# A change to a kernel

A Trainium2 kernel in raw Bass. Each change is traced through the code before it is run; then its result is given, and at the end why.

## The inputs

From the reference program:

~~~python
kernel_name = 'mk_seq_postln_d1_jaxref_r4_f91004'
_drawn_inputs = setup_inputs
def setup_inputs(seed: int=0):
    np.random.seed(seed)
    _w = jnp.asarray
    def _L0_attn_setup():
        import jax, jax.numpy as jnp
        import numpy as np
        B_SZ, L, D, N, R = (2, 512, 512, 128, 128)
        key = jax.random.key(seed)
        ks = jax.random.split(key, 8)
        s = lambda k, shape: jax.random.normal(k, shape, jnp.float32) * 0.02
        return {'x': jax.random.normal(ks[0], (B_SZ, L, D), jnp.float32), 'norm_w': jnp.ones((D,), jnp.float32), 'select_proj_w': s(ks[1], (D, D)), 'select_proj_b': jnp.zeros((D,), jnp.float32), 'select_gate': jnp.ones((D,), jnp.float32), 'x_proj_w': s(ks[2], (R + 2 * N, D)), 'dt_proj_w': s(ks[3], (D, R)), 'dt_proj_b': jnp.zeros((D,), jnp.float32), 'A_log': s(ks[4], (D, N)), 'D_param': jnp.ones((D,), jnp.float32), 'out_proj_w': s(ks[5], (D, D))}
    _L0_attn_in = _L0_attn_setup()
    def _L0_ffn_setup():
        import jax, jax.numpy as jnp
        import numpy as np
        DIM_IN = 512
        DIM_HIDDEN = 2048
        key = jax.random.key(seed)
        k_x, k_g, k_u, k_d = jax.random.split(key, 4)
        s_in = 1.0 / np.sqrt(DIM_IN)
        s_hid = 1.0 / np.sqrt(DIM_HIDDEN)
        x = jax.random.normal(k_x, (4, 512, DIM_IN), dtype=jnp.float32)
        w_gate = jax.random.uniform(k_g, (DIM_HIDDEN, DIM_IN), jnp.float32, -s_in, s_in)
        w_up = jax.random.uniform(k_u, (DIM_HIDDEN, DIM_IN), jnp.float32, -s_in, s_in)
        w_down = jax.random.uniform(k_d, (DIM_IN, DIM_HIDDEN), jnp.float32, -s_hid, s_hid)
        return {'x': x, 'w_gate': w_gate, 'w_up': w_up, 'w_down': w_down}
    _L0_ffn_in = _L0_ffn_setup()
    _d = {'L0_attn_x': _L0_attn_in['x'], 'L0_attn_norm_w': _L0_attn_in['norm_w'], 'L0_attn_select_proj_w': _L0_attn_in['select_proj_w'], 'L0_attn_select_proj_b': _L0_attn_in['select_proj_b'], 'L0_attn_select_gate': _L0_attn_in['select_gate'], 'L0_attn_x_proj_w': _L0_attn_in['x_proj_w'], 'L0_attn_dt_proj_w': _L0_attn_in['dt_proj_w'], 'L0_attn_dt_proj_b': _L0_attn_in['dt_proj_b'], 'L0_attn_A_log': _L0_attn_in['A_log'], 'L0_attn_D_param': _L0_attn_in['D_param'], 'L0_attn_out_proj_w': _L0_attn_in['out_proj_w'], 'L0_ffn_w_gate': _L0_ffn_in['w_gate'], 'L0_ffn_w_up': _L0_ffn_in['w_up'], 'L0_ffn_w_down': _L0_ffn_in['w_down']}
    _x0 = _d['L0_attn_x']
    _d['L0_attn_x'] = jax.random.normal(jax.random.fold_in(jax.random.key(seed), 1), (2, 1024, 512), dtype=_x0.dtype)
    del _x0
    return _d
def setup_inputs(seed=0):
    import zlib
    import numpy as np
    out = dict(_drawn_inputs(seed))
    spreads = {'L0_attn_norm_w': (1.0, 0.2),
     'L0_attn_select_proj_b': (0.0, 0.8),
     'L0_attn_select_gate': (1.0, 0.6),
     'L0_attn_dt_proj_b': (0.0, 0.8),
     'L0_attn_D_param': (1.0, 0.2)}
    factors = {'L0_attn_dt_proj_w': 8.0, 'L0_attn_A_log': 38.692}
    for name, (base, spread) in spreads.items():
        noise = np.random.default_rng([zlib.crc32(name.encode()), seed]).standard_normal(out[name].shape)
        drawn = base * np.exp(spread * noise) if base else spread * noise
        out[name] = jnp.asarray(drawn.astype(out[name].dtype))
    for name, factor in factors.items():
        out[name] = (out[name] * factor).astype(out[name].dtype)
    return out
~~~

## The kernel

This version passes the check below.

~~~python
from contextlib import ExitStack
import concourse.bass as bass
from concourse import mybir
BATCH, SEQ, D, N, R, HID = 2, 1024, 512, 128, 128, 2048
P = 128
KB = D // P
TOK = BATCH * SEQ
TC = 512
CHUNKS = TOK // TC
PER_SEQ = SEQ // TC
HB = HID // P
XP = R + 2 * N
NV = 5
ROW_RING = 4
W_RING = 2
WT = 2 * KB * P
def pool_blocks(n):
    return 1 + (n % 3 == 0)
class Counter:
    def __init__(self, sem):
        self.sem, self.value = sem, 0
def build(nc, xT, vecs, sel_wT, xproj_wT, dt_wT, out_wT, A_log, gu_w, down_w, outT):
    f32 = mybir.dt.float32
    ALU = mybir.AluOpType
    ACT = mybir.ActivationFunctionType
    ctx = ExitStack()
    with ctx:
        def sb(name, shape):
            return ctx.enter_context(nc.sbuf_tensor(name, shape, f32))
        def ps(name, shape):
            return ctx.enter_context(nc.psum_tensor(name, shape, f32))
        ident = sb("ident", [P, P])
        mean_mat = sb("mean_mat", [P, P])
        one = sb("one", [P, 1])
        eps_rms = sb("eps_rms", [P, 1])
        eps_ln = sb("eps_ln", [P, 1])
        vec = sb("vec", [P, NV, KB])
        neg_gate = sb("neg_gate", [P, KB])
        neg_gate_bias = sb("neg_gate_bias", [P, KB])
        A = sb("A", [P, KB, N])
        w_sel = sb("w_sel", [P, KB, D])
        w_xp = sb("w_xp", [P, KB, XP])
        w_dt = sb("w_dt", [P, D])
        w_out = sb("w_out", [P, KB, D])
        carry = sb("carry", [P, N, KB])
        dt = [sb(f"dt{i}", [P, KB, TC]) for i in range(2)]
        u = [sb(f"u{i}", [P, KB, TC]) for i in range(2)]
        b_row = sb("b_row", [P, ROW_RING, TC])
        c_row = sb("c_row", [P, ROW_RING, TC])
        b = [sb(f"b{i}", [P, KB, TC]) for i in range(2)]
        h = [sb(f"h{i}", [P, KB, TC]) for i in range(2)]
        z = [sb(f"z{i}", [P, KB, TC]) for i in range(2)]
        rinv = sb("rinv", [P, TC])
        xp_out = [sb(f"xp_out{i}", [P, TC]) for i in range(2)]
        tmp = [sb(f"tmp{i}", [P, TC]) for i in range(3)]
        v = sb("v", [P, KB, TC])
        gated = sb("gated", [P, HB, TC])
        ymod = gated[:, 0:KB, :]
        w_ring = sb("w_ring", [P, W_RING, WT])
        y_ps = ps("y_ps", [P, KB, TC])
        a_ps = ps("a_ps", [P, 2, TC])
        c_ps = ps("c_ps", [P, TC])
        work = ps("work", [P, TC])
        bc_scratch = nc.dram_tensor("bc_scratch", [CHUNKS, 2, N, TC], f32, kind="Internal").ap()
        queues = {e: [] for e in ("sync", "scalar", "vector", "gpsimd", "tensor")}
        SP, SC, VE, GP, PE = queues.keys()
        waited = {}
        counters = {}
        def counter(name):
            if name not in counters:
                counters[name] = Counter(ctx.enter_context(nc.semaphore(name)))
            return counters[name]
        def wait(engine, *points):
            for point in points:
                if point is None:
                    continue
                c, value = point
                if waited.get((engine, c), 0) < value:
                    waited[engine, c] = value
                    queues[engine].append(lambda e, s=c.sem, n=value: e.wait_ge(s, n))
        def do(engine, name, issue, by=1):
            c = counter(name)
            c.value += by
            queues[engine].append(lambda e: issue(e).then_inc(c.sem, by))
            return c, c.value
        def quiet(engine, issue):
            queues[engine].append(lambda e: issue(e))
        def dma(name, dst, src):
            return do(SP, name, lambda e: e.dma_start(dst, src), 16)
        def act(name, dst, src, func, **kw):
            return do(SC, name, lambda e: e.activation(dst, src, func, **kw))
        def over_blocks(row, blocks=KB):
            return row.unsqueeze(1).to_broadcast([P, blocks, TC])
        quiet(SC, lambda e: e.preload_act_table_set("natural_log_exp_and_others"))
        vec_in = dma("d_vec", vec[:, :, :], vecs)
        alog_in = dma("d_alog", A[:, :, :], A_log.rearrange("(k p) n -> p k n", p=P))
        wsel_in = dma("d_wsel", w_sel[:, :, :], sel_wT.rearrange("(k p) m -> p k m", p=P))
        wxp_in = dma("d_wxp", w_xp[:, :, :], xproj_wT.rearrange("(k p) m -> p k m", p=P))
        wdt_in = dma("d_wdt", w_dt[:, :], dt_wT)
        wout_in = dma("d_wout", w_out[:, :, :], out_wT.rearrange("(k p) m -> p k m", p=P))
        do(VE, "consts", lambda e: e.memset(mean_mat[:, :], 1.0 / D))
        do(VE, "consts", lambda e: e.memset(one[:, :], 1.0))
        do(VE, "consts", lambda e: e.memset(eps_rms[:, :], 1e-6))
        consts = do(VE, "consts", lambda e: e.memset(eps_ln[:, :], 1e-5))
        zeroed = do(GP, "ident", lambda e: e.memset(ident[:, :], 0.0))
        wait(GP, zeroed)
        ident_done = do(GP, "ident", lambda e: e.affine_select(
            out=ident[:, :], in_=ident[:, :], compare_op=ALU.not_equal, fill=1.0, base=0,
            pattern=[[-1, P]], channel_multiplier=1))
        norm_w, sel_b, sel_g, dt_b, d_skip = (vec[:, i, :] for i in range(NV))
        wait(VE, vec_in)
        p = do(VE, "v_small", lambda e: e.tensor_scalar(neg_gate[:, :], sel_g, -1.0, None, ALU.mult))
        wait(VE, p)
        gates = do(VE, "v_small", lambda e: e.tensor_tensor(neg_gate_bias[:, :], neg_gate[:, :], sel_b, ALU.mult))
        wait(SC, alog_in)
        p = act("a_small", A[:, :, :], A[:, :, :], ACT.Exp)
        wait(VE, p)
        A_ready = do(VE, "v_small", lambda e: e.tensor_scalar(A[:, :, :], A[:, :, :], -1.0, None, ALU.mult))
        free = {"work": None, "dt": [None, None], "u": [None, None], "tmp": [None] * 3,
                "xp_out": [None, None], "rinv": None, "gated": None, "v": None,
                "w_ring": [None] * W_RING}
        loaded_tiles = [0]
        def project(parts, first, last):
            if first:
                wait(PE, free["work"])
            for i, (w, x) in enumerate(parts):
                s, t = first and i == 0, last and i == len(parts) - 1
                issue = (lambda e, w=w, x=x, s=s, t=t: e.matmul(work[:, :], w, x, start=s, stop=t))
                if i == len(parts) - 1:
                    return do(PE, "pe_work", issue)
                quiet(PE, issue)
        ready = {}
        def prepare(c):
            U, T = u[c % 2], dt[c % 2]
            free_u, free_dt = free["u"][c % 2], free["dt"][c % 2]
            wait(SP, free_u)
            x_in = dma("d_x", U[:, :, :], xT[:, c * TC:(c + 1) * TC].rearrange("(k p) t -> p k t", p=P))
            yield
            wait(SC, x_in, free_dt)
            sq = act("a_prep", T[:, :, :], U[:, :, :], ACT.Square)
            wait(PE, sq, consts)
            p = project([(mean_mat[:, :], T[:, k, :]) for k in range(KB)], True, True)
            yield
            wait(SC, p, consts, free["rinv"])
            p = free["work"] = act("a_prep", rinv[:, :], work[:, :], ACT.Ln, bias=eps_rms[:, :])
            wait(SC, p)
            r = act("a_prep", rinv[:, :], rinv[:, :], ACT.Exp, scale=-0.5)
            yield
            wait(VE, r, x_in, vec_in)
            for k in range(KB):
                p = do(VE, "v_prep", lambda e, k=k: e.scalar_tensor_tensor(
                    U[:, k, :], U[:, k, :], norm_w[:, k:k + 1], rinv[:, :], ALU.mult, ALU.mult))
            xn = free["rinv"] = p
            yield
            for m in range(KB):
                wait(PE, xn, wsel_in)
                p = project([(w_sel[:, k, m * P:(m + 1) * P], U[:, k, :]) for k in range(KB)], True, True)
                yield
                wait(SC, p, gates)
                e_m = free["work"] = act("a_prep", T[:, m, :], work[:, :], ACT.Exp,
                                         bias=neg_gate_bias[:, m:m + 1], scale=neg_gate[:, m:m + 1])
                wait(VE, e_m)
                p = do(VE, "v_prep", lambda e, m=m: e.tensor_scalar(T[:, m, :], T[:, m, :], 1.0, None, ALU.add))
                wait(VE, p)
                p = do(VE, "v_prep", lambda e, m=m: e.reciprocal(T[:, m, :], T[:, m, :]))
                last_mask = p
            yield
            wait(VE, last_mask)
            xs = do(VE, "v_prep", lambda e: e.tensor_tensor(U[:, :, :], U[:, :, :], T[:, :, :], ALU.mult))
            rows = None
            for m in (1, 2, 0):
                buf = m % 2
                wait(PE, xs, wxp_in)
                p = project([(w_xp[:, k, m * P:(m + 1) * P], U[:, k, :]) for k in range(KB)], True, True)
                yield
                wait(SC, p, free["xp_out"][buf])
                p = free["work"] = act("a_prep", xp_out[buf][:, :], work[:, :], ACT.Copy)
                if m:
                    wait(SP, p)
                    rows = free["xp_out"][buf] = dma(f"d_rows{m}", bc_scratch[c, m - 1, :, :], xp_out[buf][:, :])
                    ready[c, "B" if m == 1 else "C"] = rows
                else:
                    delta = p
            yield
            tv, te, tw = tmp
            for m in range(KB):
                wait(PE, delta, wdt_in)
                p = free["xp_out"][0] = project([(w_dt[:, m * P:(m + 1) * P], xp_out[0][:, :])], True, True)
                yield
                wait(VE, p, free["tmp"][0])
                p = free["work"] = do(VE, "v_prep", lambda e, m=m: e.tensor_scalar(
                    tv[:, :], work[:, :], dt_b[:, m:m + 1], None, ALU.add))
                wait(VE, p, free["tmp"][1])
                p = do(VE, "v_prep", lambda e: e.scalar_tensor_tensor(
                    te[:, :], tv[:, :], -1.0, tv[:, :], ALU.mult, ALU.max))
                wait(SC, p)
                ex = act("a_prep", te[:, :], te[:, :], ACT.Exp, scale=-1.0)
                wait(SC, ex, xs)
                ln = act("a_prep", T[:, m, :], te[:, :], ACT.Ln, bias=one[:, :])
                yield
                wait(VE, ex, free["tmp"][2])
                p = do(VE, "v_prep", lambda e: e.tensor_scalar(tw[:, :], te[:, :], 1.0, 1.0, ALU.add, ALU.subtract))
                wait(VE, p, ln)
                p = do(VE, "v_prep", lambda e: e.tensor_tensor(te[:, :], te[:, :], tw[:, :], ALU.subtract))
                wait(VE, p)
                p = free["tmp"][1] = free["tmp"][2] = do(VE, "v_prep", lambda e, m=m: e.tensor_tensor(
                    T[:, m, :], T[:, m, :], te[:, :], ALU.add))
                wait(VE, p)
                dt_m = free["tmp"][0] = do(VE, "v_prep", lambda e, m=m: e.scalar_tensor_tensor(
                    T[:, m, :], tv[:, :], 0.0, T[:, m, :], ALU.max, ALU.add))
            ready[c, "dt"] = dt_m
            wait(VE, dt_m)
            ready[c, "u"] = do(VE, "v_prep", lambda e: e.tensor_tensor(
                U[:, :, :], U[:, :, :], T[:, :, :], ALU.mult))
            yield
        def load_tile(src):
            slot = loaded_tiles[0] % W_RING
            loaded_tiles[0] += 1
            wait(SP, free["w_ring"][slot])
            return w_ring[:, slot, :], dma(f"d_w{slot}", w_ring[:, slot, :], src), slot
        def layernorm(v_done):
            wait(PE, v_done)
            p = project([(mean_mat[:, :], v[:, k, :]) for k in range(KB)], True, True)
            yield
            wait(VE, p)
            cen = free["work"] = do(VE, "v_fin", lambda e: e.tensor_tensor(
                v[:, :, :], v[:, :, :], over_blocks(work[:, :]), ALU.subtract))
            wait(SC, cen, free["gated"])
            sq = act("a_fin", ymod, v[:, :, :], ACT.Square)
            yield
            wait(PE, sq)
            p = free["gated"] = project([(mean_mat[:, :], ymod[:, k, :]) for k in range(KB)], True, True)
            yield
            wait(SC, p, free["rinv"])
            p = free["work"] = act("a_fin", rinv[:, :], work[:, :], ACT.Ln, bias=eps_ln[:, :])
            wait(SC, p)
            r = act("a_fin", rinv[:, :], rinv[:, :], ACT.Exp, scale=-0.5)
            yield
            wait(VE, r)
            free["rinv"] = free["v_done"] = do(VE, "v_fin", lambda e: e.tensor_tensor(
                v[:, :, :], v[:, :, :], over_blocks(rinv[:, :]), ALU.mult))
        def finish(c, ymod_done):
            for m in range(KB):
                wait(PE, ymod_done, wout_in)
                p = project([(w_out[:, k, m * P:(m + 1) * P], ymod[:, k, :]) for k in range(KB)], True, True)
                if m == KB - 1:
                    free["gated"] = p
                yield
                wait(VE, p)
                v_done = free["work"] = do(VE, "v_fin", lambda e, m=m: e.tensor_tensor(
                    v[:, m, :], v[:, m, :], work[:, :], ALU.add))
            yield from layernorm(v_done)
            x1 = free["v_done"]
            t1 = tmp[0]
            for hb in range(HB):
                tile, w_in, slot = load_tile(gu_w[hb])
                gu = tile.rearrange("p (g k m) -> p g k m", g=2, k=KB)
                wait(PE, x1, w_in)
                p = project([(gu[:, 0, k, :], v[:, k, :]) for k in range(KB)], True, True)
                yield
                wait(SC, p, free["tmp"][0])
                p = act("a_fin", t1[:, :], work[:, :], ACT.Exp, scale=-1.0)
                wait(VE, p)
                p = do(VE, "v_fin", lambda e: e.tensor_scalar(t1[:, :], t1[:, :], 1.0, None, ALU.add))
                wait(VE, p)
                p = do(VE, "v_fin", lambda e: e.reciprocal(t1[:, :], t1[:, :]))
                wait(VE, p)
                silu = free["work"] = do(VE, "v_fin", lambda e: e.tensor_tensor(
                    t1[:, :], t1[:, :], work[:, :], ALU.mult))
                p = free["w_ring"][slot] = project([(gu[:, 1, k, :], v[:, k, :]) for k in range(KB)], True, True)
                yield
                wait(VE, p, silu, free["gated"])
                hid = free["work"] = free["tmp"][0] = do(VE, "v_fin", lambda e, hb=hb: e.tensor_tensor(
                    gated[:, hb, :], t1[:, :], work[:, :], ALU.mult))
            half = HB // 2
            for m in range(KB):
                for part in range(2):
                    tile, w_in, slot = load_tile(down_w[m, part])
                    dn = tile.rearrange("p (b m) -> p b m", b=half)
                    wait(PE, w_in, hid)
                    for q in range(2):
                        lo = q * half // 2
                        p = project([(dn[:, j, :], gated[:, part * half + j, :]) for j in range(lo, lo + half // 2)],
                                    part == 0 and q == 0, part == 1 and q == 1)
                        yield
                    free["w_ring"][slot] = p
                wait(VE, p)
                v_done = free["work"] = do(VE, "v_fin", lambda e, m=m: e.tensor_tensor(
                    v[:, m, :], v[:, m, :], work[:, :], ALU.add))
            free["gated"] = p
            yield from layernorm(v_done)
            wait(SP, free["v_done"])
            free["v"] = dma("d_out", outT[:, c * TC:(c + 1) * TC].rearrange("(k p) t -> p k t", p=P), v[:, :, :])
            yield
        steps = {}
        prev_y_read = [None]
        def at(i, name):
            return steps.get((i, name))
        def z_vector(c, n, i):
            first = pool_blocks(n)
            wait(VE, at(i, "c_ps"), at(i, "scan3"), at(i - 2, "y"))
            steps[i, "z_ve"] = do(VE, "z_ve", lambda e: e.tensor_tensor(
                z[i % 2][:, first:KB, :], h[i % 2][:, first:KB, :], over_blocks(c_ps[:, :], KB - first), ALU.mult))
            if (c + 1) % PER_SEQ:
                steps[i, "carry"] = do(VE, "carry", lambda e: e.tensor_copy(carry[:, n, :], h[i % 2][:, :, TC - 1]))
        def z_gpsimd(n, i):
            blocks = pool_blocks(n)
            wait(GP, at(i, "c_row"), at(i, f"scan{blocks - 1}"), at(i - 2, "y"))
            row = c_row[:, i % ROW_RING, :]
            steps[i, "z_gp"] = do(GP, "z_gp", lambda e: e.tensor_tensor(
                z[i % 2][:, 0:blocks, :], h[i % 2][:, 0:blocks, :], over_blocks(row, blocks), ALU.mult))
        def y_sum(n, i):
            wait(PE, at(i, "z_ve"), at(i, "z_gp"), ident_done)
            if n == 0:
                wait(PE, prev_y_read[0])
            for k in range(KB):
                issue = (lambda e, k=k: e.matmul(y_ps[:, k, :], ident[:, :], z[i % 2][:, k, :],
                                                 start=(n == 0), stop=(n == N - 1)))
                if k == KB - 1:
                    steps[i, "y"] = do(PE, "y", issue)
                else:
                    quiet(PE, issue)
        def scan_step(c, n):
            i = c * N + n
            slot = i % ROW_RING
            wait(SP, at(i - ROW_RING, "b"), ready[c, "B"])
            steps[i, "b_row"] = dma(f"d_b{slot}", b_row[:, slot, :], bc_scratch[c, 0, n, :].partition_broadcast(P))
            wait(SP, at(i - ROW_RING, "z_gp"), at(i - ROW_RING, "c_ps"), ready[c, "C"])
            steps[i, "c_row"] = dma(f"d_c{slot}", c_row[:, slot, :], bc_scratch[c, 1, n, :].partition_broadcast(P))
            wait(GP, at(i, "b_row"), ready[c, "u"], at(i - 2, "scan3"))
            steps[i, "b"] = do(GP, "b", lambda e: e.tensor_tensor(
                b[i % 2][:, :, :], u[c % 2][:, :, :], over_blocks(b_row[:, slot, :]), ALU.mult))
            if n:
                z_gpsimd(n - 1, i - 1)
            wait(SC, ready[c, "dt"], A_ready)
            wait(VE, at(i, "b"), at(i - 2, "z_gp"))
            for k in range(KB):
                wait(SC, at(i if k >= 2 else i - 1, f"scan{(k - 2) % KB}"))
                steps[i, f"a{k}"] = act("a", a_ps[:, k % 2, :], dt[c % 2][:, k, :], ACT.Exp, scale=A[:, k, n:n + 1])
                if c % PER_SEQ:
                    wait(VE, at(i - N, "carry"))
                    start = carry[:, n, k:k + 1]
                else:
                    start = 0.0
                wait(VE, at(i, f"a{k}"))
                steps[i, f"scan{k}"] = do(VE, "scan", lambda e, k=k, start=start: e.tensor_tensor_scan(
                    h[i % 2][:, k, :], a_ps[:, k % 2, :], b[i % 2][:, k, :], start, ALU.mult, ALU.add))
                if k == 0 and n:
                    z_vector(c, n - 1, i - 1)
            wait(SC, at(i, "c_row"), at(i - 1, "z_ve"))
            steps[i, "c_ps"] = act("c_ps", c_ps[:, :], c_row[:, slot, :], ACT.Copy)
            if n:
                y_sum(n - 1, i - 1)
        def run(piece):
            return next(piece, "done") != "done"
        for _ in prepare(0):
            pass
        finishing = []
        for c in range(CHUNKS):
            def background():
                if finishing:
                    yield from finish(c - 1, finishing.pop())
                if c + 1 < CHUNKS:
                    yield from prepare(c + 1)
            piece = background()
            for n in range(N):
                scan_step(c, n)
                run(piece)
            last = c * N + N - 1
            z_vector(c, N - 1, last)
            z_gpsimd(N - 1, last)
            y_sum(N - 1, last)
            free["u"][c % 2] = steps[last, "b"]
            free["dt"][c % 2] = steps[last, "a3"]
            while run(piece):
                pass
            wait(SP, free["v"])
            x_again = dma("d_xv", v[:, :, :], xT[:, c * TC:(c + 1) * TC].rearrange("(k p) t -> p k t", p=P))
            wait(VE, x_again, steps[last, "y"], free["gated"])
            for k in range(KB):
                ymod_done = do(VE, "v_fin", lambda e, k=k: e.scalar_tensor_tensor(
                    ymod[:, k, :], v[:, k, :], d_skip[:, k:k + 1], y_ps[:, k, :], ALU.mult, ALU.add))
            prev_y_read[0] = ymod_done
            finishing.append(ymod_done)
        for _ in finish(CHUNKS - 1, finishing.pop()):
            pass
        wait(SP, free["v"])
        block = ctx.enter_context(nc.Block())
        for name in queues:
            def body(e, name=name):
                for issue in queues[name]:
                    issue(e)
            {"sync": block.sync, "scalar": block.scalar, "vector": block.vector,
             "gpsimd": block.gpsimd, "tensor": block.tensor}[name](body)
def kernel(L0_attn_x, L0_attn_norm_w, L0_attn_select_proj_w, L0_attn_select_proj_b, L0_attn_select_gate,
           L0_attn_x_proj_w, L0_attn_dt_proj_w, L0_attn_dt_proj_b, L0_attn_A_log, L0_attn_D_param,
           L0_attn_out_proj_w, L0_ffn_w_gate, L0_ffn_w_up, L0_ffn_w_down):
    import numpy as np
    import concourse.bacc as bacc
    from concourse.bass_utils import run_bass_kernel_spmd
    def T(w):
        return np.ascontiguousarray(np.asarray(w).T)
    vecs = np.stack([np.asarray(a).reshape(KB, P).T for a in
                     (L0_attn_norm_w, L0_attn_select_proj_b, L0_attn_select_gate, L0_attn_dt_proj_b,
                      L0_attn_D_param)], axis=1)
    gate, up = (np.asarray(w).reshape(HB, P, KB, P).transpose(0, 3, 2, 1) for w in (L0_ffn_w_gate, L0_ffn_w_up))
    gu = np.stack([gate, up], axis=2).reshape(HB, P, WT)
    down = np.asarray(L0_ffn_w_down).reshape(KB, P, 2, HB // 2, P).transpose(0, 2, 4, 3, 1).reshape(KB, 2, P, WT)
    arrays = {
        "xT": T(np.asarray(L0_attn_x).reshape(TOK, D)),
        "vecs": vecs,
        "sel_wT": T(L0_attn_select_proj_w),
        "xproj_wT": T(L0_attn_x_proj_w),
        "dt_wT": T(L0_attn_dt_proj_w),
        "out_wT": T(L0_attn_out_proj_w),
        "A_log": np.asarray(L0_attn_A_log),
        "gu_w": gu,
        "down_w": down,
    }
    arrays = {f"in_{k}": np.ascontiguousarray(a) for k, a in arrays.items()}
    nc = bacc.Bacc("TRN2", target_bir_lowering=False, num_devices=1)
    args = [nc.dram_tensor(k, a.shape, mybir.dt.from_np(a.dtype), kind="ExternalInput").ap()
            for k, a in arrays.items()]
    out = nc.dram_tensor("outT", (D, TOK), mybir.dt.float32, kind="ExternalOutput").ap()
    build(nc, *args, out)
    r = run_bass_kernel_spmd(nc, [arrays], core_ids=[0])
    return np.ascontiguousarray(r.results[0]["outT"].T).reshape(BATCH, SEQ, D)
~~~

## The check

Each version is built for the chip and then run in the instruction-level simulator with its race detector on. The run must end, and the outputs must be finite and agree with the reference within bounds. A version can fail by a data race, a semaphore race, a deadlock, NaN or inf, wrong values, a read of memory that it has not written, or a refusal by the build. The simulator fills memory that was never written with NaN and refuses most reads of bytes that still belong to an earlier tile.

## Change 1, to the kernel above

~~~diff
--- before.py
+++ after.py
@@ -11,7 +11,8 @@
 HB = HID // P
 XP = R + 2 * N
 NV = 5
-ROW_RING = 4
+ROW_RING = 3
+Z_RING = 3
 W_RING = 2
 WT = 2 * KB * P
 def pool_blocks(n):
@@ -35,8 +36,7 @@
         eps_rms = sb("eps_rms", [P, 1])
         eps_ln = sb("eps_ln", [P, 1])
         vec = sb("vec", [P, NV, KB])
-        neg_gate = sb("neg_gate", [P, KB])
-        neg_gate_bias = sb("neg_gate_bias", [P, KB])
+        gate_bias = sb("gate_bias", [P, KB])
         A = sb("A", [P, KB, N])
         w_sel = sb("w_sel", [P, KB, D])
         w_xp = sb("w_xp", [P, KB, XP])
@@ -49,10 +49,12 @@
         c_row = sb("c_row", [P, ROW_RING, TC])
         b = [sb(f"b{i}", [P, KB, TC]) for i in range(2)]
         h = [sb(f"h{i}", [P, KB, TC]) for i in range(2)]
-        z = [sb(f"z{i}", [P, KB, TC]) for i in range(2)]
-        rinv = sb("rinv", [P, TC])
+        z = [sb(f"z{i}", [P, KB, TC]) for i in range(Z_RING)]
+        row_tmp = sb("row_tmp", [P, TC])
         xp_out = [sb(f"xp_out{i}", [P, TC]) for i in range(2)]
-        tmp = [sb(f"tmp{i}", [P, TC]) for i in range(3)]
+        t_exp = sb("t_exp", [P, TC])
+        t_one = sb("t_one", [P, TC])
+        t_gate = sb("t_gate", [P, TC])
         v = sb("v", [P, KB, TC])
         gated = sb("gated", [P, HB, TC])
         ymod = gated[:, 0:KB, :]
@@ -109,218 +111,283 @@
             pattern=[[-1, P]], channel_multiplier=1))
         norm_w, sel_b, sel_g, dt_b, d_skip = (vec[:, i, :] for i in range(NV))
         wait(VE, vec_in)
-        p = do(VE, "v_small", lambda e: e.tensor_scalar(neg_gate[:, :], sel_g, -1.0, None, ALU.mult))
-        wait(VE, p)
-        gates = do(VE, "v_small", lambda e: e.tensor_tensor(neg_gate_bias[:, :], neg_gate[:, :], sel_b, ALU.mult))
+        gates = do(VE, "v_small", lambda e: e.tensor_tensor(gate_bias[:, :], sel_g, sel_b, ALU.mult))
         wait(SC, alog_in)
         p = act("a_small", A[:, :, :], A[:, :, :], ACT.Exp)
         wait(VE, p)
         A_ready = do(VE, "v_small", lambda e: e.tensor_scalar(A[:, :, :], A[:, :, :], -1.0, None, ALU.mult))
-        free = {"work": None, "dt": [None, None], "u": [None, None], "tmp": [None] * 3,
-                "xp_out": [None, None], "rinv": None, "gated": None, "v": None,
+        free = {"dt": [None, None], "u": [None, None], "xp_out": [None, None], "row_tmp": None,
+                "t_exp": None, "t_one": None, "t_gate": None, "gated": None, "v": None,
                 "w_ring": [None] * W_RING}
         loaded_tiles = [0]
-        def project(parts, first, last):
-            if first:
-                wait(PE, free["work"])
+        banks = [work[:, :]] + [y_ps[:, k, :] for k in range(KB)]
+        bank_free = [None] * len(banks)
+        usable = [len(banks)]
+        taken = [0]
+        def take_bank():
+            index = taken[0] % usable[0]
+            taken[0] += 1
+            wait(PE, bank_free[index])
+            return index
+        def project(parts, index, first=True, last=True):
             for i, (w, x) in enumerate(parts):
                 s, t = first and i == 0, last and i == len(parts) - 1
-                issue = (lambda e, w=w, x=x, s=s, t=t: e.matmul(work[:, :], w, x, start=s, stop=t))
+                issue = (lambda e, w=w, x=x, s=s, t=t: e.matmul(banks[index], w, x, start=s, stop=t))
                 if i == len(parts) - 1:
                     return do(PE, "pe_work", issue)
                 quiet(PE, issue)
+        def blocks_of(x):
+            return [x[:, k, :] for k in range(x.shape[1])]
+        def exp_and_log(src, exp_dst, log_dst, src_ready, log_free, **affine):
+            wait(SC, src_ready)
+            read = act("a_back", exp_dst, src, ACT.Abs, **affine)
+            wait(SC, read)
+            e_done = act("a_back", exp_dst, exp_dst, ACT.Exp, scale=-1.0)
+            wait(SC, e_done, log_free, consts)
+            log_done = act("a_back", log_dst, exp_dst, ACT.Ln, bias=one[:, :])
+            return read, e_done, log_done
+        def inverse_root(index, p, eps):
+            wait(SC, p, consts, free["row_tmp"])
+            p = act("a_back", row_tmp[:, :], banks[index], ACT.Ln, bias=eps[:, :])
+            wait(SC, p)
+            p = free["row_tmp"] = act("a_back", banks[index], row_tmp[:, :], ACT.Exp, scale=-0.5)
+            return p
         ready = {}
         def prepare(c):
             U, T = u[c % 2], dt[c % 2]
-            free_u, free_dt = free["u"][c % 2], free["dt"][c % 2]
-            wait(SP, free_u)
+            wait(SP, free["u"][c % 2])
             x_in = dma("d_x", U[:, :, :], xT[:, c * TC:(c + 1) * TC].rearrange("(k p) t -> p k t", p=P))
             yield
-            wait(SC, x_in, free_dt)
-            sq = act("a_prep", T[:, :, :], U[:, :, :], ACT.Square)
+            yield
+            wait(SC, x_in, free["dt"][c % 2])
+            for k in range(KB):
+                sq = act("a_back", T[:, k, :], U[:, k, :], ACT.Square)
+                if k % 2:
+                    yield
+            index = take_bank()
             wait(PE, sq, consts)
-            p = project([(mean_mat[:, :], T[:, k, :]) for k in range(KB)], True, True)
-            yield
-            wait(SC, p, consts, free["rinv"])
-            p = free["work"] = act("a_prep", rinv[:, :], work[:, :], ACT.Ln, bias=eps_rms[:, :])
-            wait(SC, p)
-            r = act("a_prep", rinv[:, :], rinv[:, :], ACT.Exp, scale=-0.5)
-            yield
-            wait(VE, r, x_in, vec_in)
-            for k in range(KB):
-                p = do(VE, "v_prep", lambda e, k=k: e.scalar_tensor_tensor(
-                    U[:, k, :], U[:, k, :], norm_w[:, k:k + 1], rinv[:, :], ALU.mult, ALU.mult))
-            xn = free["rinv"] = p
-            yield
+            p = project([(mean_mat[:, :], x) for x in blocks_of(T)], index)
+            yield
+            yield
+            root = inverse_root(index, p, eps_rms)
+            yield
+            wait(VE, root, x_in, vec_in)
+            for k in range(KB):
+                xn = do(VE, "v_back", lambda e, k=k, index=index: e.scalar_tensor_tensor(
+                    U[:, k, :], U[:, k, :], norm_w[:, k:k + 1], banks[index], ALU.mult, ALU.mult))
+                if k % 2:
+                    yield
+            bank_free[index] = xn
             for m in range(KB):
+                index = take_bank()
                 wait(PE, xn, wsel_in)
-                p = project([(w_sel[:, k, m * P:(m + 1) * P], U[:, k, :]) for k in range(KB)], True, True)
+                p = project([(w_sel[:, k, m * P:(m + 1) * P], U[:, k, :]) for k in range(KB)], index)
+                yield
                 yield
                 wait(SC, p, gates)
-                e_m = free["work"] = act("a_prep", T[:, m, :], work[:, :], ACT.Exp,
-                                         bias=neg_gate_bias[:, m:m + 1], scale=neg_gate[:, m:m + 1])
-                wait(VE, e_m)
-                p = do(VE, "v_prep", lambda e, m=m: e.tensor_scalar(T[:, m, :], T[:, m, :], 1.0, None, ALU.add))
-                wait(VE, p)
-                p = do(VE, "v_prep", lambda e, m=m: e.reciprocal(T[:, m, :], T[:, m, :]))
-                last_mask = p
-            yield
-            wait(VE, last_mask)
-            xs = do(VE, "v_prep", lambda e: e.tensor_tensor(U[:, :, :], U[:, :, :], T[:, :, :], ALU.mult))
-            rows = None
+                s_done = act("a_back", banks[index], banks[index], ACT.Identity,
+                             bias=gate_bias[:, m:m + 1], scale=sel_g[:, m:m + 1])
+                wait(SC, free["t_exp"])
+                _, _, ln = exp_and_log(banks[index], t_exp[:, :], t_exp[:, :], s_done, None)
+                yield
+                wait(VE, ln)
+                p = free["t_exp"] = bank_free[index] = do(VE, "v_back", lambda e, m=m, index=index: e.scalar_tensor_tensor(
+                    T[:, m, :], banks[index], 0.0, t_exp[:, :], ALU.min, ALU.subtract))
+            yield
+            for m in range(KB):
+                index = taken[0] % usable[0]
+                taken[0] += 1
+                wait(SC, p, bank_free[index])
+                mask = act("a_back", banks[index], T[:, m, :], ACT.Exp)
+                yield
+                wait(VE, mask)
+                xs = bank_free[index] = do(VE, "v_back", lambda e, m=m, index=index: e.tensor_tensor(
+                    U[:, m, :], U[:, m, :], banks[index], ALU.mult))
             for m in (1, 2, 0):
                 buf = m % 2
+                index = take_bank()
                 wait(PE, xs, wxp_in)
-                p = project([(w_xp[:, k, m * P:(m + 1) * P], U[:, k, :]) for k in range(KB)], True, True)
+                p = project([(w_xp[:, k, m * P:(m + 1) * P], U[:, k, :]) for k in range(KB)], index)
+                yield
                 yield
                 wait(SC, p, free["xp_out"][buf])
-                p = free["work"] = act("a_prep", xp_out[buf][:, :], work[:, :], ACT.Copy)
+                p = bank_free[index] = act("a_back", xp_out[buf][:, :], banks[index], ACT.Copy)
                 if m:
                     wait(SP, p)
-                    rows = free["xp_out"][buf] = dma(f"d_rows{m}", bc_scratch[c, m - 1, :, :], xp_out[buf][:, :])
-                    ready[c, "B" if m == 1 else "C"] = rows
+                    ready[c, "B" if m == 1 else "C"] = free["xp_out"][buf] = \
+                        dma(f"d_rows{m}", bc_scratch[c, m - 1, :, :], xp_out[buf][:, :])
                 else:
                     delta = p
-            yield
-            tv, te, tw = tmp
             for m in range(KB):
+                index = take_bank()
                 wait(PE, delta, wdt_in)
-                p = free["xp_out"][0] = project([(w_dt[:, m * P:(m + 1) * P], xp_out[0][:, :])], True, True)
-                yield
-                wait(VE, p, free["tmp"][0])
-                p = free["work"] = do(VE, "v_prep", lambda e, m=m: e.tensor_scalar(
-                    tv[:, :], work[:, :], dt_b[:, m:m + 1], None, ALU.add))
-                wait(VE, p, free["tmp"][1])
-                p = do(VE, "v_prep", lambda e: e.scalar_tensor_tensor(
-                    te[:, :], tv[:, :], -1.0, tv[:, :], ALU.mult, ALU.max))
+                p = free["xp_out"][0] = project([(w_dt[:, m * P:(m + 1) * P], xp_out[0][:, :])], index)
+                yield
                 wait(SC, p)
-                ex = act("a_prep", te[:, :], te[:, :], ACT.Exp, scale=-1.0)
-                wait(SC, ex, xs)
-                ln = act("a_prep", T[:, m, :], te[:, :], ACT.Ln, bias=one[:, :])
-                yield
-                wait(VE, ex, free["tmp"][2])
-                p = do(VE, "v_prep", lambda e: e.tensor_scalar(tw[:, :], te[:, :], 1.0, 1.0, ALU.add, ALU.subtract))
-                wait(VE, p, ln)
-                p = do(VE, "v_prep", lambda e: e.tensor_tensor(te[:, :], te[:, :], tw[:, :], ALU.subtract))
+                s_done = act("a_back", banks[index], banks[index], ACT.Identity, bias=dt_b[:, m:m + 1])
+                wait(SC, free["t_exp"])
+                _, ex, ln = exp_and_log(banks[index], t_exp[:, :], T[:, m, :], s_done, xs)
+                yield
+                wait(GP, ex, free["t_one"])
+                p = do(GP, "g_back", lambda e: e.tensor_scalar(t_one[:, :], t_exp[:, :], 1.0, 1.0, ALU.add, ALU.subtract))
+                wait(GP, p)
+                p = do(GP, "g_back", lambda e: e.tensor_tensor(t_exp[:, :], t_exp[:, :], t_one[:, :], ALU.subtract))
+                wait(GP, p, ln)
+                log1p = free["t_one"] = free["t_exp"] = do(GP, "g_back", lambda e, m=m: e.tensor_tensor(
+                    T[:, m, :], T[:, m, :], t_exp[:, :], ALU.add))
+                yield
+                yield
+                wait(VE, log1p, s_done)
+                dt_m = do(VE, "v_back", lambda e, m=m, index=index: e.scalar_tensor_tensor(
+                    T[:, m, :], banks[index], 0.0, T[:, m, :], ALU.max, ALU.add))
+                yield
+                wait(SC, dt_m)
+                p = act("a_back", banks[index], T[:, m, :], ACT.Copy)
+                yield
                 wait(VE, p)
-                p = free["tmp"][1] = free["tmp"][2] = do(VE, "v_prep", lambda e, m=m: e.tensor_tensor(
-                    T[:, m, :], T[:, m, :], te[:, :], ALU.add))
-                wait(VE, p)
-                dt_m = free["tmp"][0] = do(VE, "v_prep", lambda e, m=m: e.scalar_tensor_tensor(
-                    T[:, m, :], tv[:, :], 0.0, T[:, m, :], ALU.max, ALU.add))
-            ready[c, "dt"] = dt_m
-            wait(VE, dt_m)
-            ready[c, "u"] = do(VE, "v_prep", lambda e: e.tensor_tensor(
-                U[:, :, :], U[:, :, :], T[:, :, :], ALU.mult))
-            yield
+                u_m = bank_free[index] = do(VE, "v_back", lambda e, m=m, index=index: e.tensor_tensor(
+                    U[:, m, :], U[:, m, :], banks[index], ALU.mult))
+            ready[c, "dt"], ready[c, "u"] = dt_m, u_m
         def load_tile(src):
             slot = loaded_tiles[0] % W_RING
             loaded_tiles[0] += 1
             wait(SP, free["w_ring"][slot])
             return w_ring[:, slot, :], dma(f"d_w{slot}", w_ring[:, slot, :], src), slot
         def layernorm(v_done):
+            index = take_bank()
             wait(PE, v_done)
-            p = project([(mean_mat[:, :], v[:, k, :]) for k in range(KB)], True, True)
+            p = project([(mean_mat[:, :], x) for x in blocks_of(v)], index)
+            yield
             yield
             wait(VE, p)
-            cen = free["work"] = do(VE, "v_fin", lambda e: e.tensor_tensor(
-                v[:, :, :], v[:, :, :], over_blocks(work[:, :]), ALU.subtract))
+            for k in range(KB):
+                cen = do(VE, "v_back", lambda e, k=k, index=index: e.tensor_tensor(
+                    v[:, k, :], v[:, k, :], banks[index], ALU.subtract))
+                if k % 2:
+                    yield
+            bank_free[index] = cen
             wait(SC, cen, free["gated"])
-            sq = act("a_fin", ymod, v[:, :, :], ACT.Square)
-            yield
+            for k in range(KB):
+                sq = act("a_back", ymod[:, k, :], v[:, k, :], ACT.Square)
+                if k % 2:
+                    yield
+            index = take_bank()
             wait(PE, sq)
-            p = free["gated"] = project([(mean_mat[:, :], ymod[:, k, :]) for k in range(KB)], True, True)
-            yield
-            wait(SC, p, free["rinv"])
-            p = free["work"] = act("a_fin", rinv[:, :], work[:, :], ACT.Ln, bias=eps_ln[:, :])
-            wait(SC, p)
-            r = act("a_fin", rinv[:, :], rinv[:, :], ACT.Exp, scale=-0.5)
-            yield
-            wait(VE, r)
-            free["rinv"] = free["v_done"] = do(VE, "v_fin", lambda e: e.tensor_tensor(
-                v[:, :, :], v[:, :, :], over_blocks(rinv[:, :]), ALU.mult))
-        def finish(c, ymod_done):
+            p = free["gated"] = project([(mean_mat[:, :], x) for x in blocks_of(ymod)], index)
+            yield
+            yield
+            root = inverse_root(index, p, eps_ln)
+            yield
+            wait(VE, root)
+            for k in range(KB):
+                bank_free[index] = free["v_done"] = do(VE, "v_back", lambda e, k=k, index=index: e.tensor_tensor(
+                    v[:, k, :], v[:, k, :], banks[index], ALU.mult))
+                if k % 2:
+                    yield
+        def finish(c):
+            wait(VE, x_again[c], steps[c * N + N - 1, "y"], free["gated"])
+            for k in range(KB):
+                ymod_done = do(VE, "v_back", lambda e, k=k: e.scalar_tensor_tensor(
+                    ymod[:, k, :], v[:, k, :], d_skip[:, k:k + 1], y_ps[:, k, :], ALU.mult, ALU.add))
+            y_read[0] = ymod_done
+            if c == CHUNKS - 1:
+                usable[0] = len(banks)
+                bank_free[1:] = [ymod_done] * KB
+            yield
             for m in range(KB):
+                index = take_bank()
                 wait(PE, ymod_done, wout_in)
-                p = project([(w_out[:, k, m * P:(m + 1) * P], ymod[:, k, :]) for k in range(KB)], True, True)
-                if m == KB - 1:
-                    free["gated"] = p
+                p = project([(w_out[:, k, m * P:(m + 1) * P], ymod[:, k, :]) for k in range(KB)], index)
+                free["gated"] = p
+                yield
                 yield
                 wait(VE, p)
-                v_done = free["work"] = do(VE, "v_fin", lambda e, m=m: e.tensor_tensor(
-                    v[:, m, :], v[:, m, :], work[:, :], ALU.add))
+                v_done = bank_free[index] = do(VE, "v_back", lambda e, m=m, index=index: e.tensor_tensor(
+                    v[:, m, :], v[:, m, :], banks[index], ALU.add))
             yield from layernorm(v_done)
             x1 = free["v_done"]
-            t1 = tmp[0]
             for hb in range(HB):
                 tile, w_in, slot = load_tile(gu_w[hb])
                 gu = tile.rearrange("p (g k m) -> p g k m", g=2, k=KB)
+                g = take_bank()
                 wait(PE, x1, w_in)
-                p = project([(gu[:, 0, k, :], v[:, k, :]) for k in range(KB)], True, True)
-                yield
-                wait(SC, p, free["tmp"][0])
-                p = act("a_fin", t1[:, :], work[:, :], ACT.Exp, scale=-1.0)
-                wait(VE, p)
-                p = do(VE, "v_fin", lambda e: e.tensor_scalar(t1[:, :], t1[:, :], 1.0, None, ALU.add))
-                wait(VE, p)
-                p = do(VE, "v_fin", lambda e: e.reciprocal(t1[:, :], t1[:, :]))
-                wait(VE, p)
-                silu = free["work"] = do(VE, "v_fin", lambda e: e.tensor_tensor(
-                    t1[:, :], t1[:, :], work[:, :], ALU.mult))
-                p = free["w_ring"][slot] = project([(gu[:, 1, k, :], v[:, k, :]) for k in range(KB)], True, True)
+                p = project([(gu[:, 0, k, :], v[:, k, :]) for k in range(KB)], g)
+                yield
+                yield
+                wait(SC, free["t_exp"])
+                _, _, ln = exp_and_log(banks[g], t_exp[:, :], t_exp[:, :], p, None)
+                yield
+                wait(SC, free["t_gate"])
+                g_copy = act("a_back", t_gate[:, :], banks[g], ACT.Copy)
+                wait(VE, ln)
+                log_sig = do(VE, "v_back", lambda e, g=g: e.scalar_tensor_tensor(
+                    t_exp[:, :], banks[g], 0.0, t_exp[:, :], ALU.min, ALU.subtract))
+                yield
+                wait(SC, log_sig)
+                sig = free["t_exp"] = act("a_back", banks[g], t_exp[:, :], ACT.Exp)
+                yield
+                wait(VE, sig, g_copy)
+                silu = bank_free[g] = do(VE, "v_back", lambda e, g=g: e.tensor_tensor(
+                    t_gate[:, :], t_gate[:, :], banks[g], ALU.mult))
+                up = take_bank()
+                p = free["w_ring"][slot] = project([(gu[:, 1, k, :], v[:, k, :]) for k in range(KB)], up)
+                yield
                 yield
                 wait(VE, p, silu, free["gated"])
-                hid = free["work"] = free["tmp"][0] = do(VE, "v_fin", lambda e, hb=hb: e.tensor_tensor(
-                    gated[:, hb, :], t1[:, :], work[:, :], ALU.mult))
-            half = HB // 2
+                hid = bank_free[up] = free["t_gate"] = do(VE, "v_back", lambda e, hb=hb, up=up: e.tensor_tensor(
+                    gated[:, hb, :], t_gate[:, :], banks[up], ALU.mult))
+            half, quarter = HB // 2, HB // 4
             for m in range(KB):
+                index = take_bank()
                 for part in range(2):
                     tile, w_in, slot = load_tile(down_w[m, part])
                     dn = tile.rearrange("p (b m) -> p b m", b=half)
                     wait(PE, w_in, hid)
                     for q in range(2):
-                        lo = q * half // 2
-                        p = project([(dn[:, j, :], gated[:, part * half + j, :]) for j in range(lo, lo + half // 2)],
-                                    part == 0 and q == 0, part == 1 and q == 1)
+                        p = project([(dn[:, j, :], gated[:, part * half + j, :])
+                                     for j in range(q * quarter, (q + 1) * quarter)],
+                                    index, first=(part == 0 and q == 0), last=(part == 1 and q == 1))
+                        yield
                         yield
                     free["w_ring"][slot] = p
                 wait(VE, p)
-                v_done = free["work"] = do(VE, "v_fin", lambda e, m=m: e.tensor_tensor(
-                    v[:, m, :], v[:, m, :], work[:, :], ALU.add))
+                v_done = bank_free[index] = do(VE, "v_back", lambda e, m=m, index=index: e.tensor_tensor(
+                    v[:, m, :], v[:, m, :], banks[index], ALU.add))
             free["gated"] = p
             yield from layernorm(v_done)
             wait(SP, free["v_done"])
             free["v"] = dma("d_out", outT[:, c * TC:(c + 1) * TC].rearrange("(k p) t -> p k t", p=P), v[:, :, :])
-            yield
         steps = {}
-        prev_y_read = [None]
+        x_again, y_read = {}, [None]
         def at(i, name):
             return steps.get((i, name))
         def z_vector(c, n, i):
             first = pool_blocks(n)
-            wait(VE, at(i, "c_ps"), at(i, "scan3"), at(i - 2, "y"))
+            wait(VE, at(i, "c_ps"), at(i, "scan3"), at(i - Z_RING, "y"))
             steps[i, "z_ve"] = do(VE, "z_ve", lambda e: e.tensor_tensor(
-                z[i % 2][:, first:KB, :], h[i % 2][:, first:KB, :], over_blocks(c_ps[:, :], KB - first), ALU.mult))
+                z[i % Z_RING][:, first:KB, :], h[i % 2][:, first:KB, :], over_blocks(c_ps[:, :], KB - first), ALU.mult))
+        def keep_state(c, n, i):
             if (c + 1) % PER_SEQ:
-                steps[i, "carry"] = do(VE, "carry", lambda e: e.tensor_copy(carry[:, n, :], h[i % 2][:, :, TC - 1]))
+                wait(SC, at(i, "scan3"))
+                steps[i, "carry"] = act("carry", carry[:, n, :], h[i % 2][:, :, TC - 1], ACT.Copy)
         def z_gpsimd(n, i):
             blocks = pool_blocks(n)
-            wait(GP, at(i, "c_row"), at(i, f"scan{blocks - 1}"), at(i - 2, "y"))
+            wait(GP, at(i, "c_row"), at(i, f"scan{blocks - 1}"), at(i - Z_RING, "y"))
             row = c_row[:, i % ROW_RING, :]
             steps[i, "z_gp"] = do(GP, "z_gp", lambda e: e.tensor_tensor(
-                z[i % 2][:, 0:blocks, :], h[i % 2][:, 0:blocks, :], over_blocks(row, blocks), ALU.mult))
+                z[i % Z_RING][:, 0:blocks, :], h[i % 2][:, 0:blocks, :], over_blocks(row, blocks), ALU.mult))
         def y_sum(n, i):
             wait(PE, at(i, "z_ve"), at(i, "z_gp"), ident_done)
             if n == 0:
-                wait(PE, prev_y_read[0])
-            for k in range(KB):
-                issue = (lambda e, k=k: e.matmul(y_ps[:, k, :], ident[:, :], z[i % 2][:, k, :],
+                wait(PE, y_read[0], *bank_free[1:])
+            for k in range(KB):
+                issue = (lambda e, k=k: e.matmul(y_ps[:, k, :], ident[:, :], z[i % Z_RING][:, k, :],
                                                  start=(n == 0), stop=(n == N - 1)))
                 if k == KB - 1:
                     steps[i, "y"] = do(PE, "y", issue)
                 else:
                     quiet(PE, issue)
-        def scan_step(c, n):
+        def scan_step(c, n, piece):
             i = c * N + n
             slot = i % ROW_RING
             wait(SP, at(i - ROW_RING, "b"), ready[c, "B"])
@@ -333,7 +400,7 @@
             if n:
                 z_gpsimd(n - 1, i - 1)
             wait(SC, ready[c, "dt"], A_ready)
-            wait(VE, at(i, "b"), at(i - 2, "z_gp"))
+            wait(VE, at(i, "b"), at(i - 2, "z_gp"), at(i - 2, "carry"))
             for k in range(KB):
                 wait(SC, at(i if k >= 2 else i - 1, f"scan{(k - 2) % KB}"))
                 steps[i, f"a{k}"] = act("a", a_ps[:, k % 2, :], dt[c % 2][:, k, :], ACT.Exp, scale=A[:, k, n:n + 1])
@@ -347,42 +414,43 @@
                     h[i % 2][:, k, :], a_ps[:, k % 2, :], b[i % 2][:, k, :], start, ALU.mult, ALU.add))
                 if k == 0 and n:
                     z_vector(c, n - 1, i - 1)
+                    y_sum(n - 1, i - 1)
+                if k == 1:
+                    if n:
+                        keep_state(c, n - 1, i - 1)
+                    run(piece)
+                if k == 2:
+                    run(piece)
             wait(SC, at(i, "c_row"), at(i - 1, "z_ve"))
             steps[i, "c_ps"] = act("c_ps", c_ps[:, :], c_row[:, slot, :], ACT.Copy)
-            if n:
-                y_sum(n - 1, i - 1)
         def run(piece):
             return next(piece, "done") != "done"
         for _ in prepare(0):
             pass
-        finishing = []
+        usable[0] = 1
         for c in range(CHUNKS):
             def background():
-                if finishing:
-                    yield from finish(c - 1, finishing.pop())
+                if c:
+                    yield from finish(c - 1)
                 if c + 1 < CHUNKS:
                     yield from prepare(c + 1)
             piece = background()
             for n in range(N):
-                scan_step(c, n)
-                run(piece)
+                scan_step(c, n, piece)
+            rest = 0
+            while run(piece):
+                rest += 1
+            print("chunk", c, "rest", rest)
             last = c * N + N - 1
             z_vector(c, N - 1, last)
             z_gpsimd(N - 1, last)
             y_sum(N - 1, last)
+            keep_state(c, N - 1, last)
             free["u"][c % 2] = steps[last, "b"]
             free["dt"][c % 2] = steps[last, "a3"]
-            while run(piece):
-                pass
             wait(SP, free["v"])
-            x_again = dma("d_xv", v[:, :, :], xT[:, c * TC:(c + 1) * TC].rearrange("(k p) t -> p k t", p=P))
-            wait(VE, x_again, steps[last, "y"], free["gated"])
-            for k in range(KB):
-                ymod_done = do(VE, "v_fin", lambda e, k=k: e.scalar_tensor_tensor(
-                    ymod[:, k, :], v[:, k, :], d_skip[:, k:k + 1], y_ps[:, k, :], ALU.mult, ALU.add))
-            prev_y_read[0] = ymod_done
-            finishing.append(ymod_done)
-        for _ in finish(CHUNKS - 1, finishing.pop()):
+            x_again[c] = dma("d_xv", v[:, :, :], xT[:, c * TC:(c + 1) * TC].rearrange("(k p) t -> p k t", p=P))
+        for _ in finish(CHUNKS - 1):
             pass
         wait(SP, free["v"])
         block = ctx.enter_context(nc.Block())
~~~

### Trace

1. The diff, hunk by hunk.
 - `ROW_RING` 4→3, new `Z_RING = 3`: `b_row`, `c_row`, `z`, semaphores `d_b{slot}`/`d_c{slot}`.
 - `neg_gate*` become `gate_bias`; `rinv` becomes `row_tmp`; `tmp` becomes `t_exp`, `t_one`, `t_gate`.
 - `project` takes a bank from `banks` (work plus four y_ps banks); `bank_free`, `usable`, `taken` are new.
 - `exp_and_log`, `inverse_root` are new; `prepare`, `layernorm`, `finish` are rewritten, with `a_back`, `v_back`, `g_back`.
 - `carry` moves to ScalarE in `keep_state`; the final y_ps read moves into `finish`; `y_sum` moves to k == 0.
 - `scan_step` runs background twice; the drain precedes the last z; a print is added.

2. Space. The old large tensors add to 189,440 bytes per partition, plus about 120 in small ones. The rows lose 2×2048, z gains 8192, and the other renamed tensors keep their size: about 193,650 bytes. The Trainium skill puts usable SBUF near 208 KiB (212,992), so it fits. PSUM stays 4+2+1+1 = 8 banks.

3. Does a ring of three lose a reader? Step i=3 reuses slot 0 and waits `at(0,"b")` for b_row, and `z_gp`, `c_ps` of 0 for c_row. z_gp(0) was created in step 1, so no wait is None. Step 130 (chunk 1, n=2) waits on step 127, whose z_gp was created after the loop of chunk 0. For z, z(i-1) at step i waits y(i-4); at step 4, z(3) in slot 0 waits y(0), created in step 1. The DMA counters are per slot, and slot reuse follows consumption of the previous increment. Closed.

4. Does moving carry leave h unprotected? `keep_state` waits scan3, copies `h[i % 2][:, :, TC - 1]`, and the scan now waits `at(i - 2, "carry")`. At step 2 that is carry(0), created in step 1 at k == 1. At step 129 it is carry(127), created after the loop. Chunk 1 reads `carry` behind `at(i - N, "carry")`. Chunk 2 overwrites it only after a chunk 2 scan3, later on VectorE than the chunk 1 reads. Closed.

5. Can y_ps be overwritten before it is read? `finish(c)` runs first in step 0 of chunk c+1 at k == 1, setting `y_read[0]`. The new accumulation opens at step 1, k == 0, with `wait(PE, y_read[0], *bank_free[1:])`. So `y_read` is set first. prepare(0) uses all five banks, and each body stores `bank_free[index]` before the index comes round. In the last finish, `bank_free[1:] = [ymod_done] * KB` covers the reuse. Closed.

6. Could a cycle form? Every wait names an already created point and each queue keeps creation order, including y(i-1) ahead of background matmuls and the drain ahead of z(last). The lowest unfinished instruction always has its inputs. No deadlock.

7. prepare, dt part, bank `index`: PE writes; ScalarE Identity in place (`s_done`); Abs waits it; Exp, Ln follow. GpSimd touches only t_one, t_exp, T, all SBUF. VectorE's max waits `log1p`, which waits `ln`, after Abs. The Copy into the bank waits dt_m, and `u_m` waits the Copy. T is overwritten by Ln behind `xs`, the last of four, itself behind the last mask. Each engine's turn in the bank is ordered.

8. prepare, gating part: `min(s,0) - ln(1+exp(-|s|))` is log sigmoid, as intended; the STT waits `ln`, and the next PE write waits `bank_free[index]`. The mask waits `p` for m=3, covering all four T blocks and all w_sel reads of U. x_in waits the last `b`. t_exp passes through `free["t_exp"]` to the GpSimd readers. Closed. No VectorE instruction takes two PSUM tensor inputs.

9. layernorm and inverse_root: the Ln reads the bank, the Exp waits it and writes the bank, and VectorE waits `root`. ymod is released through `free["gated"]`. v reaches d_out after the last `v_done`. Closed.

10. The FFN gate, hb=0, bank g=0 in chunk 1. ScalarE order: Abs reads `banks[g]`, Exp, Ln (`ln`), then `g_copy = act("a_back", t_gate[:, :], banks[g], ACT.Copy)`. VectorE: `wait(VE, ln)`, then log_sig with input `banks[g]`. Is log_sig held behind g_copy? Its value is `ln`, one below g_copy on `a_back`, so it is not. Nor does g_copy wait for log_sig: its own wait is `free["t_gate"]`, from hb=1 on the previous hid. Both start as Ln ends and each streams 512 columns out of the same 2 KiB bank on all 128 partitions.

11. Two reads carry no value dependence, so does it matter? The Trainium skill (PSUM) says two different engines on one bank and quadrant collide, ScalarE read with VectorE read included, the error being raised and the readers mostly getting wrong data. The next lines do not cure it: `wait(SC, log_sig)` orders the later Exp, and `wait(VE, sig, g_copy)` orders silu, both after the pair. Every other bank handoff in steps 7 to 9 has a wait between engines; this one alone has none, 16 times per chunk.

12. The rest of this block: silu waits g_copy, so t_gate is filled first. The up matmul with one usable bank waits `bank_free[0]` = silu. The down sums hold one index over four calls, with start only at the first. Values are right apart from the collision.

13. Weighing. Rings, carry, y_ps reuse, queue order and numerics close. What remains is the unordered pair g_copy and log_sig on one PSUM bank. Its overlap is nearly certain whenever t_gate is already free. The uncertainty is whether the detector counts two reads as a bank conflict; the chip does. The forecast is a conflict on that bank.

Verdict before the run: it fails with a data race (chance of passing: 42 in 100).

### Result

The version failed with a data race.

~~~text
RaceCondition: Single-core race (core 0)
WRITE(t_exp) without proper synchronization with prior op READ(t_exp) which is Activation instruction #34, but this WRITE is only synchronized with Activation instructions through #33.
Prior Instruction I-2914 : ACT Activation wait:S[v_back]>=12 out=[dt.float32@dt0_set:[[2048, 128], [1, 512]]] in=[dt.float32@t_exp_set:[[512, 128], [1, 512]], dt.float32@one_set:[[1, 128], [1, 1]], 1, 0] func=ActivationFunctionType.Ln  update:S[a_back]++1
Current Instruction I-18148 :  PL TensorTensor wait:S[g_back]>=1 out=[dt.float32@t_exp_set:[[512, 128], [1, 512]]] in=[dt.float32@t_exp_set:[[512, 128], [1, 512]], dt.float32@t_one_set:[[512, 128], [1, 512]]] op=AluOpType.subtract  update:S[g_back]++1
~~~

## Trying a fix

The message says Pool's subtract writes `t_exp` while the `Ln` into `dt0`, Activation #34, may still read it; synchronization reaches only #33. With the one `a_small` Exp, 29 `a_back` instructions precede the dt part, so at m = 0 Identity, Abs, Exp and Ln are #31 to #34. GpSimd waits `ex` (#33), writes `t_one`, then `wait(GP, p)` gives only `g_back` >= 1 before `t_exp` is overwritten; `ln` is waited one instruction late. The change set this off: the old VectorE code waited `p, ln` before this subtract. The repair must put `ln` before the write; GpSimd's first operation only reads `t_exp` and may stay early. A neighbouring slip is step 10's pair: `log_sig` waits `ln`, not `g_copy`, on a shared PSUM bank. Waiting `g_copy` covers both.

~~~diff
--- before.py
+++ after.py
@@ -231,5 +231,5 @@
                 wait(GP, ex, free["t_one"])
                 p = do(GP, "g_back", lambda e: e.tensor_scalar(t_one[:, :], t_exp[:, :], 1.0, 1.0, ALU.add, ALU.subtract))
-                wait(GP, p)
+                wait(GP, p, ln)
                 p = do(GP, "g_back", lambda e: e.tensor_tensor(t_exp[:, :], t_exp[:, :], t_one[:, :], ALU.subtract))
                 wait(GP, p, ln)
@@ -320,5 +320,5 @@
                 wait(SC, free["t_gate"])
                 g_copy = act("a_back", t_gate[:, :], banks[g], ACT.Copy)
-                wait(VE, ln)
+                wait(VE, g_copy)
                 log_sig = do(VE, "v_back", lambda e, g=g: e.scalar_tensor_tensor(
                     t_exp[:, :], banks[g], 0.0, t_exp[:, :], ALU.min, ALU.subtract))
~~~

The subtract now starts after the last ScalarE read of `t_exp`, for every m and chunk. `log_sig` starts after both ScalarE reads of its bank, since `g_copy` follows `ln` on the same counter. Both awaited points are created before their waiters and depend on nothing later in those queues, so no cycle appears. Space and counts stay unchanged. The remaining risk is a second race or a value error that the early stop hid; the other handoffs recount as ordered. Chance of passing: 85 in 100.

The patched version passed the check.

The patched version passed, which bears out the first hunk: the subtract into `t_exp` now waits `ln`. The second hunk was not run alone, so the pass does not prove it was needed. The patch cures the fault and keeps the change, giving up only the overlap of that subtract with Ln and of `log_sig` with `g_copy`. The later `wait(GP, p, ln)` adds no order for `ln`. The patched version was not run on a chip.

## Why change 1 failed

The rule is that a write must be ordered after another engine's read of the same bytes where that read needs the old value. It comes from the message and from the Trainium skill's overview, which calls unsynchronized access by the independent engines a real hazard. Before the change `wait(VE, p, ln)` stood ahead of the subtract into `te`. A chip could be harmed: nothing kept Ln ahead of the subtract, though the intervening `tensor_scalar` may often hide it (not run).

The trace in hindsight. The outcome was reached by a wrong cause: steps 10 and 11 decided it on `g_copy` against `log_sig`, which the message does not name.

Step 8 is false: "to the GpSimd readers. Closed." GpSimd also writes `t_exp`, in the subtract, before it waits `ln`. Step 13 is false: "What remains is the unordered pair"; the `t_exp` pair remained too. Step 10's "Both start as Ln ends" is false for chunk 1: a `yield` stands between `exp_and_log` and `g_copy`, so `scan_step` first queues at least one more Exp on ScalarE and one more scan on VectorE, and the overlap that step 13 calls "nearly certain" is unsupported there. Step 7 noted that `log1p` waits `ln`, but passed over the subtract one instruction earlier.

The pair of step 10 is unordered in the failing version, and the patched version orders it by `wait(VE, g_copy)`. Whether the checker objects to two reads of one bank stays open, since no run tested that pair alone; on a chip such reads collide when they overlap, by the page that step 11 names.

To carry over. When a chain of in-place steps moves to another engine, check for each instruction that overwrites a shared temporary that every other engine's read of the old value is ordered before that write, directly or through other waits, and not only before the next instruction.
